# A change to a kernel

A Trainium2 kernel in raw Bass for eight cores. Each change is traced through the code before it is run; then its result is given, and at the end why.

## The inputs

From the reference program:

~~~python
kernel_name = 'mk_seq_postln_d1_jaxref_1024_b21275'
def setup_inputs(seed: int = 0):
    np.random.seed(seed)
    _w = jnp.asarray
    def _L0_attn_setup():
        import jax, jax.numpy as jnp
        import numpy as np
        B, S, D, K = (4, 4096, 1024, 64)
        key = jax.random.key(seed)
        kx, kq, kk, kv, ko = jax.random.split(key, 5)
        scale = 1.0 / np.sqrt(D)
        return {'x': jax.random.normal(kx, (B, S, D), dtype=jnp.float32), 'Wq': jax.random.uniform(kq, (K, D), dtype=jnp.float32, minval=-scale, maxval=scale), 'Wk': jax.random.uniform(kk, (K, D), dtype=jnp.float32, minval=-scale, maxval=scale), 'Wv': jax.random.uniform(kv, (K, D), dtype=jnp.float32, minval=-scale, maxval=scale), 'Wo': jax.random.uniform(ko, (D, K), dtype=jnp.float32, minval=-1.0 / np.sqrt(K), maxval=1.0 / np.sqrt(K))}
    _L0_attn_in = _L0_attn_setup()
    def _L0_ffn_setup():
        import jax, jax.numpy as jnp
        import numpy as np
        B, S, H, E, K, F = (4, 2048, 1024, 8, 512, 4096)
        key = jax.random.key(seed)
        k0, k1, k2, k3 = jax.random.split(key, 4)
        sc = lambda d: 1.0 / np.sqrt(d).astype(np.float32)
        return {'x': jax.random.normal(k0, (B, S, H), jnp.float32), 'Wg': jax.random.normal(k1, (E, H), jnp.float32) * sc(H), 'W1': jax.random.normal(k2, (E, H, F), jnp.float32) * sc(H), 'b1': jnp.zeros((E, F), jnp.float32), 'W2': jax.random.normal(k3, (E, F, H), jnp.float32) * sc(F), 'b2': jnp.zeros((E, H), jnp.float32)}
    _L0_ffn_in = _L0_ffn_setup()
    _d = {
        "L0_attn_x": _L0_attn_in["x"],
        "L0_attn_Wq": _L0_attn_in["Wq"],
        "L0_attn_Wk": _L0_attn_in["Wk"],
        "L0_attn_Wv": _L0_attn_in["Wv"],
        "L0_attn_Wo": _L0_attn_in["Wo"],
        "L0_ffn_Wg": _L0_ffn_in["Wg"],
        "L0_ffn_W1": _L0_ffn_in["W1"],
        "L0_ffn_b1": _L0_ffn_in["b1"],
        "L0_ffn_W2": _L0_ffn_in["W2"],
        "L0_ffn_b2": _L0_ffn_in["b2"],
    }
    _x0 = _d["L0_attn_x"]
    _d["L0_attn_x"] = jax.random.normal(jax.random.fold_in(jax.random.key(seed), 1), (8, 2048, 1024), dtype=_x0.dtype)
    del _x0
    return _d
~~~

## The kernel

This version passes the check below. Parts that the changes do not touch are left out, as marked.

~~~python
import numpy as np
import ml_dtypes
import concourse.bass as bass
import concourse.mybir as mybir
from concourse.bass_utils import run_bass_kernel_spmd
from contextlib import ExitStack
F32 = mybir.dt.float32
BF16 = mybir.dt.bfloat16
I32 = mybir.dt.int32
AF = mybir.ActivationFunctionType
ALU = mybir.AluOpType
IOA = bass.IndirectOffsetOnAxis
AX = mybir.AxisListType.X
S = 2048
D = 1024
HT = 8
E = 8
F = 4096
FT = 32
QD = 64
KSEL = 512
NCH = S // 128
NG = 4
NS = KSEL // 128
EPS = 1e-5
ROUNDS = 10
RING = 14
NPC = 16
T_FFN = FT + 2 * (3 + NS)
V_FFN = 2 * NS
S_ORDER = [[0, 1, 2, 3], [2, 3, 0, 1]]
AM_OFF = [0, 512, 896, 1152]
EARLY = 6
def piece_done(gi):
    e, k = divmod(gi, NPC)
    if k < 8:
        return e * T_FFN + 4 * (k + 1)
    hh, q = divmod(k - 8, 4)
    base = e * T_FFN + FT + hh * (3 + NS)
    return base + (q + 1 if q < 3 else 3 + NS)
def out_done(e, hh, i):
    return e * T_FFN + FT + hh * (3 + NS) + 3 + i + 1
def build_program():
    nc = bass.Bass("TRN2", target_bir_lowering=False)
    def din(name, shape, dt=F32):
        return nc.dram_tensor(name, shape, dt, kind="ExternalInput").ap()
# ... lines 47 to 55 left out
    b2_d = din("b2", [E, D])
# ... lines 57 to 59 left out
    out_d = nc.dram_tensor("out", [S, D], F32, kind="ExternalOutput").ap()
    x1acc = nc.dram_tensor("x1acc", [S, D], F32, kind="Internal").ap()
    x1bf = nc.dram_tensor("x1bf", [S, D], BF16, kind="Internal").ap()
    with ExitStack() as st_:
        def sb(name, shape, dt=F32):
            return st_.enter_context(nc.sbuf_tensor(name, shape, dt))
        def sem(name):
            return st_.enter_context(nc.semaphore(name))
        big0 = sb("big0", [128, FT * 512], BF16)
        ring = sb("ring", [128, RING, 4096], BF16)
        exT2 = [sb(f"exT{i}", [128, HT * KSEL], BF16) for i in range(2)]
        exg = sb("exg", [128, NS, D], BF16)
        outsb = sb("outsb", [128, NS, D], F32)
        pick_a = sb("pick_a", [128, NCH, 128], BF16)
        def h1T(k_):
            return big0[:, k_ * KSEL:(k_ + 1) * KSEL]
        slot = [ring[:, i, :].rearrange("p (j f) -> p j f", j=HT) for i in range(RING)]
# ... lines 77 to 79 left out
        def two_slots(i):
            return ring[:, i:i + 2, :].rearrange("p s f -> p (s f)").bitcast(F32)
        xn = [outsb[:]] + [two_slots(i).rearrange("p (c d) -> p c d", d=D)
                           for i in (8, 10, 12)]
        x2 = ring[:, 2:10, :].rearrange("p s f -> p (s f)").bitcast(F32).rearrange(
            "p (c d) -> p c d", d=D)
        xsel = [t.bitcast(F32).rearrange("p (c d) -> p c d", d=D)
                for t in (exg[:].rearrange("p s d -> p (s d)"), exT2[0][:])]
        pre_f = two_slots(6)
        wkvq_f = pre_f[:, 0:1536]
        woT_f = pre_f[0:QD, 1536:2560]
# ... lines 91 to 117 left out
        ones_b = sb("ones_b", [1, 128], BF16)
# ... lines 119 to 156 left out
        G2 = [sb(f"G{i}", [128, NS]) for i in range(2)]
        idx2 = [sb(f"idx{i}", [128, NS], I32) for i in range(2)]
        b1f = sb("b1f", [128, E, FT])
        b2bf2 = [sb(f"b2bf{i}", [1, D], BF16) for i in range(2)]
        cb = sb("cb_s", [128, 1060], BF16)
        cf = sb("cf_s", [128, 128])
        cns = sb("cns", [128, 2])
# ... lines 164 to 167 left out
        before = cb[:, 768:896]
# ... lines 169 to 171 left out
        C_EPS = cns[:, 0:1]
        C_NEG = cns[0:QD, 1:2]
# ... lines 174 to 184 left out
        bank = [st_.enter_context(nc.psum_tensor(f"bank{i}", [128, 512], F32))
# ... lines 186 to 197 left out
        PS4 = [bank[2], bank[3], bank[0], bank[1]]
# ... lines 199 to 205 left out
        s_xn = [sem(f"s_xn{g}") for g in range(NG)]
# ... lines 207 to 219 left out
        s_q = sem("s_q")
        s_gx = sem("s_gx")
# ... lines 222 to 236 left out
        s_del = sem("s_del")
# ... lines 238 to 245 left out
        s_sm = sem("s_sm")
        s_norm = sem("s_norm")
        s_x1b = sem("s_x1b")
        s_x1st = sem("s_x1st")
        s_probT = sem("s_probT")
        s_cnt = sem("s_cnt")
        s_sum = sem("s_sum")
# ... lines 253 to 260 left out
        s_ext = sem("s_ext")
        s_exe = sem("s_exe")
        s_wld = [sem(f"s_wld{i}") for i in range(RING)]
        s_b2p = [sem("s_b2a"), sem("s_b2b")]
        s_tffn = sem("s_tffn")
        s_vffn = sem("s_vffn")
        s_affn = sem("s_affn")
        s_gsc = sem("s_gsc")
# ... lines 269 to 272 left out
        s_shift2 = sem("s_shift2")
        s_norm2 = sem("s_norm2")
        s_ost = sem("s_ost")
        s_xsel = sem("s_xsel")
        s_fvar = sem("s_fvar")
        s_fln = sem("s_fln")
        s_frstd = sem("s_frstd")
# ... lines 280 to 285 left out
        def _(sync):
            def load_xT(g):
                if g >= 2:
                    sync.wait_ge(s_gx, g - 1)
                sync.dma_start(out=xTf[g % 2].rearrange("p k t -> p (k t)"),
                               in_=xT_d[g]).then_inc(s_xT[g], 16)
            def load_xn(g):
                sync.dma_start(
                    out=xn[g],
                    in_=x_d[512 * g:512 * (g + 1), :].rearrange("(c p) d -> p c d", p=128),
                ).then_inc(s_xn[g], 16)
            sync.dma_start(out=wg_f.rearrange("p k e -> p (k e)"),
                           in_=wg_d).then_inc(s_wg, 16)
            sync.dma_start(out=wkvq_f, in_=wkvq_d).then_inc(s_wkvq, 16)
            for h, s_half in ((0, s_xT[0]), (1, s_xTh)):
                sync.dma_start(
                    out=xTf[0][:, 4 * h:4 * h + 4, :].rearrange("p k t -> p (k t)"),
                    in_=xT_d[0, :, 2048 * h:2048 * (h + 1)]).then_inc(s_half, 16)
            sync.dma_start(out=cb[:], in_=cb_d).then_inc(s_cst, 16)
            sync.dma_start(out=woN_f.rearrange("p k m -> p (k m)"),
                           in_=woN_d).then_inc(s_woN, 16)
            load_xT(1)
            sync.dma_start(out=woT_f, in_=woT_d).then_inc(s_woT, 16)
            sync.dma_start(out=cf[:], in_=cf_d).then_inc(s_cst, 16)
            load_xn(0)
            load_xT(2)
            load_xn(1)
            load_xT(3)
            load_xn(2)
            load_xn(3)
            for g in range(NG):
                sync.wait_ge(s_norm, 4 * (g + 1))
                sync.dma_start(
                    out=x1acc[512 * g:512 * (g + 1), :].rearrange("(c p) d -> p c d", p=128),
                    in_=xn[g]).then_inc(s_x1st, 16)
            sync.wait_ge(s_gsc, 16 * NS * (E - 1))
            for c in range(NCH):
                if c % 2 == 0:
                    sync.wait_ge(s_tffn, piece_done((E - 1) * NPC + 2 + c // 2))
                sync.dma_start(out=x2[:, c, :],
                               in_=x1acc[128 * c:128 * (c + 1), :]).then_inc(s_x2ld[c], 16)
            for c in range(NCH):
                sync.wait_ge(s_norm2, c + 1)
                sync.dma_start(out=out_d[128 * c:128 * (c + 1), :],
                               in_=x2[:, c, :]).then_inc(s_ost, 16)
            sync.wait_ge(s_ost, 16 * NCH)
        @block.gpsimd
        def _(gpsimd):
            def wload(gi):
                e, k = divmod(gi, NPC)
                if gi >= RING:
                    gpsimd.wait_ge(s_tffn, piece_done(gi - RING))
                src = w1_d[e, k] if k < 8 else w2_d[e, (k - 8) // 4, (k - 8) % 4]
                gpsimd.dma_start(out=ring[:, gi % RING, :],
                                 in_=src).then_inc(s_wld[gi % RING], 16)
            def gathers(e):
                gpsimd.wait_ge(s_idx, e + 1)
                if e > 0:
                    gpsimd.wait_ge(s_ext, NS * e)
                for sN in range(NS):
                    gpsimd.indirect_dma_start(
                        exg[:, sN, :], None,
                        x1bf, IOA(idx2[e % 2][:, sN:sN + 1], 0),
                    ).then_inc(s_gat, 16)
            def b2load(e):
                if e >= 2:
                    gpsimd.wait_ge(s_tffn, out_done(e - 2, 1, NS - 1))
                gpsimd.dma_start(out=b2bf2[e % 2][:],
                                 in_=b2_d[e:e + 1, :]).then_inc(s_b2p[e % 2], 16)
            def scatter_adds(e):
                if e > 0:
                    gpsimd.wait_ge(s_gsc, 16 * NS * e)
                gpsimd.wait_ge(s_vffn, e * V_FFN + V_FFN)
                for sN in range(NS):
                    gpsimd.indirect_dma_start(
                        x1acc, IOA(idx2[e % 2][:, sN:sN + 1], 0),
                        outsb[:, sN, :], None,
                        compute_op=ALU.add,
                    ).then_inc(s_gsc, 16)
            gpsimd.wait_ge(s_woT, 16)
            gpsimd.tensor_copy(woT_b, woT_f).then_inc(s_woTb, 1)
            b2load(0)
            b2load(1)
            def cast_hi(g):
                gpsimd.wait_ge(s_xT[g], 16)
                gpsimd.wait_ge(s_xTc, g)
                if g >= 2:
                    gpsimd.wait_ge(s_q, g - 1)
                gpsimd.tensor_copy(xTb[g % 2][:, 4:8, :],
                                   xTf[g % 2][:, 4:8, :]).then_inc(s_xTc, 1)
            def norm(g):
                gpsimd.wait_ge(s_nmr, g + 1)
                for c in range(4 * g, 4 * g + 4):
                    gpsimd.tensor_scalar(xn[g][:, c % 4, :], xn[g][:, c % 4, :],
                                         rstd1[:, c:c + 1], nmr1[:, c:c + 1],
                                         ALU.mult, ALU.add).then_inc(s_norm, 1)
                gpsimd.wait_ge(s_norm, 4 * (g + 1))
                gpsimd.dma_start(
                    out=x1bf[512 * g:512 * (g + 1), :].rearrange("(c p) d -> p c d", p=128),
                    in_=xn[g]).then_inc(s_x1b, 16)
            cast_hi(1)
            cast_hi(2)
            norm(0)
            cast_hi(3)
            norm(1)
            gpsimd.wait_ge(s_xn[3], 16)
            wload(0)
            wload(1)
            norm(2)
            wload(2)
            wload(3)
            norm(3)
            wload(4)
            wload(5)
            gpsimd.wait_ge(s_x1b, 16 * NG)
            gathers(0)
            wload(6)
            wload(7)
            gpsimd.wait_ge(s_x1st, 16 * NG)
            for gi in range(8, RING):
                wload(gi)
            for gi in range(RING, E * NPC):
                e, k = divmod(gi - RING, NPC)
                wload(gi)
                if k == 0 and e > 0:
                    scatter_adds(e - 1)
                if k == 3 and e + 1 < E:
                    gathers(e + 1)
                if k == 12 and e + 2 < E:
                    b2load(e + 2)
            gpsimd.wait_ge(s_ext, NS * E)
            gpsimd.wait_ge(s_gsc, 16 * NS * (E - 1))
            for sN in range(NS):
                gpsimd.indirect_dma_start(
                    xsel[sN // 2][:, sN % 2, :], None,
                    x1acc, IOA(idx2[(E - 1) % 2][:, sN:sN + 1], 0),
                ).then_inc(s_xsel, 16)
            gpsimd.wait_ge(s_ost, 16 * NCH)
            for i in range(NS):
                sN = S_ORDER[1][i]
# ... lines 426 to 432 left out
        def _(tensor):
            def mm_kv(g, lo, hi):
                for kt in range(lo, hi):
                    mm = tensor.matmul(bank[0][:], wkvq_b[:, kt, 0:128], xTb[g % 2][:, kt, :],
                                       start=False, stop=(kt == HT - 1))
                return mm
            def mm_q(g, lo, hi):
                for kt in range(lo, hi):
                    mm = tensor.matmul(bank[1][0:QD, :], wkvq_b[:, kt, 128:192],
                                       xTb[g % 2][:, kt, :],
                                       start=False, stop=(kt == HT - 1))
                return mm
            def bias_kv():
                tensor.matmul(bank[0][:], kbias[:], one_row[:], start=True, stop=False)
            def bias_q():
                tensor.matmul(bank[1][0:QD, :], ones_b[0:1, 0:QD], one_row[:],
                              start=True, stop=False)
            def t_kv(g):
                tensor.wait_ge(s_feat, 2 * g - 1)
                tensor.wait_ge(s_vb, g)
                if g >= 2:
                    tensor.wait_ge(s_x1p, 4 * (g - 2) + 1)
                bias_kv()
                tensor.wait_ge(s_xTb, g + 1)
                mm_kv(g, 0, 4)
                tensor.wait_ge(s_xTc, g + 1)
                mm_kv(g, 4, HT).then_inc(s_kv, 1)
            def t_q(g):
                tensor.wait_ge(s_feat, 2 * g)
                bias_q()
                mm_q(g, 0, HT).then_inc(s_q, 1)
            def t_gate(g):
                if g > 0:
                    tensor.wait_ge(s_part, g)
                    tensor.wait_ge(s_amb, 4 * g)
                for kt in range(HT):
                    for c in range(4):
                        mm = tensor.matmul(gx_ps[32 * c:32 * (c + 1), :], wg_c[:, kt, :],
                                           xTf[g % 2][:, kt, 128 * c:128 * (c + 1)],
                                           start=(kt == 0), stop=(kt == HT - 1))
                mm.then_inc(s_gx, 1)
            def t_am(g):
                tensor.wait_ge(s_feat, 2 * g + 2)
# ... lines 476 to 479 left out
                for c in range(4):
                    mm = tensor.transpose(kvt_ps[:, 128 * c:128 * (c + 1)],
                                          KVb[:, 128 * c:128 * (c + 1)], identb)
                mm.then_inc(s_kvt, 1)
                for j in range(4):
                    mm = tensor.matmul(am_ps[j], KVb[0:QD, 128 * j:128 * (j + 1)],
# ... lines 486 to 506 left out
            def t_gd(g):
                if g + 1 < NG:
                    tensor.wait_ge(s_feat, 2 * g + 4)
                tensor.wait_ge(s_part, g + 1)
                tensor.transpose(xt_ps, part[g % 2], identf)
                tensor.wait_ge(s_numf, g + 1)
                for c in range(4):
                    mm = tensor.matmul(gd_ps[:, c, :], num_f[:, 128 * c:128 * (c + 1)], gw_e[:],
                                       start=True, stop=True)
                mm.then_inc(s_gd, 1)
            def t_delta(g, c, b):
                tensor.matmul(bank[b][:], num_b[:, 128 * c:128 * (c + 1)],
                              woT_b[:, 0:512], start=True, stop=True)
                tensor.matmul(bank[b + 1][:], num_b[:, 128 * c:128 * (c + 1)],
                              woT_b[:, 512:1024], start=True, stop=True).then_inc(s_del, 1)
# ... lines 522 to 536 left out
            for kt in range(HT):
                mm = tensor.matmul(gw_ps, woN_f[:, kt, :], wg_c[:, kt, 0:E],
                                   start=(kt == 0), stop=(kt == HT - 1))
            mm.then_inc(s_gw, 1)
            tensor.wait_ge(s_cst, 32)
            t_am(0)
# ... lines 543 to 572 left out
            for r in range(ROUNDS):
                tensor.wait_ge(s_cnt, r + 1)
                tensor.matmul(bank[3][:, 0:8], same, cnt[:],
                              start=True, stop=True).then_inc(s_sum, 1)
            tensor.wait_ge(s_tot, 1)
            tensor.matmul(bank[3][:, 0:2], before, tot[:], start=True, stop=True)
            tensor.matmul(bank[3][:, 2:4], same, tot[:],
                          start=True, stop=True).then_inc(s_base, 1)
            tensor.wait_ge(s_slot, 1)
            tensor.transpose(bank[2][:, 0:128], slot_t, identf).then_inc(s_slotT, 1)
            def t_dispatch(e):
                tensor.wait_ge(s_pick, e + 1)
                for c in range(NCH):
                    mm = tensor.matmul(ps_gd, pick_a[:, c, :],
                                       pay[:, c, :, :].rearrange("p s v -> p (s v)"),
                                       start=(c == 0), stop=(c == NCH - 1))
                mm.then_inc(s_disp, 1)
            def t_exT(e, sN):
                if sN == 0:
                    tensor.wait_ge(s_gat, 16 * NS * (e + 1))
                if NS * e + sN >= 2:
                    tensor.wait_ge(s_exe, NS * e + sN - 1)
                for kt in range(HT):
                    mm = tensor.transpose(ps_ex[sN % 2][:, 128 * kt:128 * (kt + 1)],
                                          exg[:, sN, 128 * kt:128 * (kt + 1)], identb)
                mm.then_inc(s_ext, 1)
            t_dispatch(0)
            for sN in range(NS):
                t_exT(0, sN)
            for e in range(E):
                AB = e * FT
                VB = e * V_FFN
                tensor.wait_ge(s_exe, NS * (e + 1))
                for g8 in range(8):
                    if g8 == 2 and e + 1 < E:
                        t_dispatch(e + 1)
                    gi = e * NPC + g8
                    tensor.wait_ge(s_wld[gi % RING], 16 * (gi // RING + 1))
                    for jj in range(4):
                        kk = g8 * 4 + jj
                        if AB + kk - 1 > 0:
                            tensor.wait_ge(s_affn, AB + kk - 1)
                        if kk < 2 and e > 0:
                            tensor.wait_ge(s_vffn, VB - 4 + kk + 1)
                        for kt in range(HT):
                            mm = tensor.matmul(bank[kk % 2][:],
                                               slot[gi % RING][:, kt, 128 * jj:128 * (jj + 1)],
                                               exT2[e % 2][:, kt * KSEL:(kt + 1) * KSEL],
                                               start=(kt == 0), stop=(kt == HT - 1))
                        mm.then_inc(s_tffn, 1)
                tensor.wait_ge(s_b2p[e % 2], 16 * (e // 2 + 1))
                if e > 0:
                    tensor.wait_ge(s_vffn, VB)
                for hh in range(2):
                    for q in range(4):
                        gi = e * NPC + 8 + 4 * hh + q
                        tensor.wait_ge(s_wld[gi % RING], 16 * (gi // RING + 1))
                        if hh == 0:
                            tensor.wait_ge(s_affn, AB + 8 * (q + 1))
                        for i in range(NS):
# ... lines 633 to 635 left out
                            if hh == 1 and q == 0:
                                tensor.wait_ge(s_vffn, VB + sN + 1)
                            for f in range(8):
                                mm = tensor.matmul(PS4[sN][:],
                                                   h1T(8 * q + f)[:, 128 * sN:128 * (sN + 1)],
                                                   slot[gi % RING][:, f, :],
                                                   start=(q == 0 and f == 0), stop=False)
                            if q == 3:
                                mm = tensor.matmul(PS4[sN][:], ones_b[:],
                                                   b2bf2[e % 2][0:1, 512 * hh:512 * (hh + 1)],
                                                   start=False, stop=True)
                                mm.then_inc(s_tffn, 1)
                        if q < 3:
                            mm.then_inc(s_tffn, 1)
                        if hh == 1 and e + 1 < E:
                            t_exT(e + 1, q)
        @block.vector
        def _(vector):
            vcnt = [0]
            def vg(ins):
                ins.then_inc(s_vself, 1)
                vcnt[0] += 1
                vector.wait_ge(s_vself, vcnt[0])
            def cast_lo(g):
                vector.wait_ge(s_xT[g], 16)
                if g >= 2:
                    vector.wait_ge(s_q, g - 1)
                vector.tensor_copy(xTb[g % 2][:, 0:4, :],
                                   xTf[g % 2][:, 0:4, :]).then_inc(s_xTb, 1)
            def feats(g):
                vector.wait_ge(s_exp, 2 * g + 1)
                if g > 0:
                    vector.wait_ge(s_am, g)
                vector.scalar_tensor_tensor(KVb[0:QD, :], exp_k, 1.0, bank[0][0:QD, :],
                                            ALU.min, ALU.max).then_inc(s_feat, 1)
                vector.wait_ge(s_exp, 2 * g + 2)
                vector.scalar_tensor_tensor(Qb[g % 2], exp_q, 1.0, bank[1][0:QD, :],
                                            ALU.min, ALU.max).then_inc(s_feat, 1)
            def stats_a(g):
                cs = slice(4 * g, 4 * g + 4)
                vg(vector.tensor_tensor(mean1[:, cs], sums[:, cs, 0], sums[:, cs, 1], ALU.add))
                vg(vector.tensor_scalar_mul(mean1[:, cs], mean1[:, cs], 1.0 / D))
                vg(vector.tensor_tensor(msq1[:, cs], mean1[:, cs], mean1[:, cs], ALU.mult))
                vector.wait_ge(s_sq, 4 * g + 4)
                vector.scalar_tensor_tensor(var1[:, cs], ssq[:, cs], 1.0 / D, msq1[:, cs],
                                            ALU.mult, ALU.subtract).then_inc(s_var, 1)
            def stats_b(g):
                cs = slice(4 * g, 4 * g + 4)
                vector.wait_ge(s_rstd, g + 1)
                vector.scalar_tensor_tensor(nmr1[:, cs], mean1[:, cs], -1.0, rstd1[:, cs],
                                            ALU.mult, ALU.mult).then_inc(s_nmr, 1)
                vg(vector.tensor_tensor(
                    lg[:, cs, :], lgx[:, cs, :],
# ... lines 689 to 694 left out
            def stats_c(g):
                cs = slice(4 * g, 4 * g + 4)
                vector.wait_ge(s_esm, g + 1)
                vg(vector.reduce_sum(esum[:, cs].unsqueeze(2), e_sb[:, cs, :], AX))
                vg(vector.reciprocal(erec[:, cs], esum[:, cs]))
                vector.tensor_tensor(
                    sm_sb[:, cs, :], e_sb[:, cs, :],
                    erec[:, cs].unsqueeze(2).broadcast_to((128, 4, E)),
                    ALU.mult).then_inc(s_sm, 1)
            vector.memset(one_row[:], 1.0)
            vector.memset(ones_b[:], 1.0)
# ... lines 706 to 717 left out
            def masks(g):
                vector.wait_ge(s_am, g + 1)
                for j in range(4):
                    n = 128 * (4 - j)
                    vector.tensor_tensor(amb[:, AM_OFF[j]:AM_OFF[j] + n],
                                         am_ps[j], cmask[:, 0:n],
                                         ALU.mult).then_inc(s_amb, 1)
            def x_plus_attn(g, c, b):
                cc = 4 * g + c
                vector.wait_ge(s_del, cc + 1)
                vector.scalar_tensor_tensor(
                    xn[g][:, c, 0:512], bank[b][:], rden[:, cc:cc + 1],
                    xn[g][:, c, 0:512], ALU.mult, ALU.add,
                    accum_out=sums[:, cc, 0:1])
                vector.scalar_tensor_tensor(
                    xn[g][:, c, 512:1024], bank[b + 1][:], rden[:, cc:cc + 1],
                    xn[g][:, c, 512:1024], ALU.mult, ALU.add,
                    accum_out=sums[:, cc, 1:2]).then_inc(s_x1p, 1)
# ... lines 736 to 830 left out
            vector.scalar_tensor_tensor(slot_t, gt, 4096.0, eq,
                                        ALU.add, ALU.add).then_inc(s_slot, 1)
            vg(vector.tensor_copy(gsplit[:, :, :, 1], gres))
            vg(vector.tensor_tensor(gsplit[:, :, :, 2], gres, gsplit[:, :, :, 1],
# ... lines 835 to 843 left out
            def picks(e):
                if e > 0:
                    vector.wait_ge(s_disp, e)
                vector.tensor_tensor(
                    pick_a[:],
                    slot_a[:, :, e].unsqueeze(2).broadcast_to((128, NCH, 128)),
                    iota_s[:, 0:128].unsqueeze(1).broadcast_to((128, NCH, 128)),
                    ALU.is_equal)
                vg(vector.tensor_tensor(
                    pick_b[:],
                    slot_b[:, :, e].unsqueeze(2).broadcast_to((128, NCH, NS)),
                    iota_s[:, 128:128 + NS].unsqueeze(1).broadcast_to((128, NCH, NS)),
                    ALU.is_equal))
                vector.tensor_tensor(
                    pay[:, :, :, 0:2],
                    pick_b[:].unsqueeze(3).broadcast_to((128, NCH, NS, 2)),
                    ids_sb.unsqueeze(2).broadcast_to((128, NCH, NS, 2)),
                    ALU.mult)
                vector.tensor_tensor(
                    pay[:, :, :, 2:5],
                    pick_b[:].unsqueeze(3).broadcast_to((128, NCH, NS, 3)),
                    gsplit[:, :, e, :].unsqueeze(2).broadcast_to((128, NCH, NS, 3)),
                    ALU.mult).then_inc(s_pick, 1)
            def slots_of(e):
                if e >= 2:
                    vector.wait_ge(s_gsc, 16 * NS * (e - 1))
                vector.wait_ge(s_disp, e + 1)
                vg(vector.tensor_copy(dg[:].rearrange("p s v -> p (s v)"), ps_gd))
                vector.scalar_tensor_tensor(idx2[e % 2][:], dg[:, :, 1], 128.0,
                                            dg[:, :, 0], ALU.mult,
                                            ALU.add).then_inc(s_idx, 1)
                vg(vector.tensor_tensor(gsum[:], dg[:, :, 2], dg[:, :, 3], ALU.add))
                vg(vector.tensor_tensor(G2[e % 2][:], gsum[:], dg[:, :, 4], ALU.add))
            picks(0)
            slots_of(0)
            for e in range(E - 1):
                picks(e + 1)
                slots_of(e + 1)
                for hh in range(2):
                    for i in range(NS):
                        sN = S_ORDER[hh][i]
                        if hh == 0 and i == 0 and e > 0:
                            vector.wait_ge(s_gsc, 16 * NS * e)
                        vector.wait_ge(s_tffn, out_done(e, hh, i))
                        vector.tensor_scalar(outsb[:, sN, 512 * hh:512 * (hh + 1)],
                                             PS4[sN][:], G2[e % 2][:, sN:sN + 1],
                                             None, ALU.mult).then_inc(s_vffn, 1)
            def stats2(c):
                vector.wait_ge(s_x2ld[c], 16)
                vector.bn_stats(half_st[:, c, 0:6], x2[:, c, 0:512])
                vg(vector.bn_stats(half_st[:, c, 6:12], x2[:, c, 512:1024]))
                vector.bn_aggr(mv[:, c, :], half_st[:, c, :]).then_inc(s_var2, 1)
            def shift_of(c):
                vector.wait_ge(s_rstd2, c + 1)
                vector.scalar_tensor_tensor(shift2[:, c:c + 1], mv[:, c, 0:1], -1.0,
                                            rstd2[:, c:c + 1], ALU.mult,
                                            ALU.mult).then_inc(s_shift2, 1)
            def last_half(hh, i):
                e = E - 1
                sN = S_ORDER[hh][i]
                hs = slice(512 * hh, 512 * (hh + 1))
                vector.wait_ge(s_tffn, out_done(e, hh, i))
                vector.scalar_tensor_tensor(outsb[:, sN, hs], PS4[sN][:],
                                            G2[e % 2][:, sN:sN + 1],
                                            xsel[sN // 2][:, sN % 2, hs],
                                            ALU.mult, ALU.add).then_inc(s_vffn, 1)
                vector.wait_ge(s_vffn, e * V_FFN + NS * hh + i + 1)
                vg(vector.bn_stats(fin_st[:, sN, 6 * hh:6 * hh + 6], outsb[:, sN, hs]))
            EARLY_CH = 12
            stats2(0)
            for c in range(EARLY_CH):
                stats2(c + 1)
                shift_of(c)
            vector.wait_ge(s_xsel, 16 * NS)
            for i in range(NS):
                last_half(0, i)
            for c in range(EARLY_CH, NCH):
# ... lines 921 to 923 left out
            def fin_var(i):
                sN = S_ORDER[1][i]
                last_half(1, i)
                vector.bn_aggr(fin_mv[:, sN, :], fin_st[:, sN, :]).then_inc(s_fvar, 1)
            fin_var(0)
            for i in range(NS):
# ... lines 930 to 933 left out
                vector.scalar_tensor_tensor(fin_shift[:, sN:sN + 1], fin_mv[:, sN, 0:1], -1.0,
                                            fin_rstd[:, sN:sN + 1], ALU.mult,
                                            ALU.mult).then_inc(s_fshift, 1)
        @block.scalar
        def _(scalar):
# ... lines 939 to 942 left out
            def exp_kv(g):
                scalar.wait_ge(s_kv, g + 1)
                if g > 0:
                    scalar.wait_ge(s_feat, 2 * g)
                scalar.activation(exp_k, bank[0][0:QD, :], AF.Exp,
                                  bias=C_NEG).then_inc(s_exp, 1)
                if g > 0:
                    scalar.wait_ge(s_am, g)
                scalar.activation(KVb[QD:128, :], bank[0][QD:128, :],
                                  AF.Copy).then_inc(s_vb, 1)
            def exp_of_q(g):
                scalar.wait_ge(s_q, g + 1)
                scalar.activation(exp_q, bank[1][0:QD, :], AF.Exp,
                                  bias=C_NEG).then_inc(s_exp, 1)
            def parts(g):
                scalar.wait_ge(s_gx, g + 1)
                if g >= 2:
                    scalar.wait_ge(s_gd, g - 1)
                scalar.activation(part[g % 2], gx_ps, AF.Copy).then_inc(s_part, 1)
            def squares(g, c):
                cc = 4 * g + c
                scalar.wait_ge(s_x1p, cc + 1)
                if cc > 0:
                    scalar.wait_ge(s_sq, cc)
                scalar.activation(sq_scr[:], xn[g][:, c, :], AF.Square,
                                  accum_out=ssq[:, cc:cc + 1]).then_inc(s_sq, 1)
            def rstd_of_x1(g):
                cs = slice(4 * g, 4 * g + 4)
                scalar.wait_ge(s_var, g + 1)
                scalar.activation(ln1[:, cs], var1[:, cs], AF.Ln,
                                  bias=C_EPS).then_inc(s_ln, 1)
                scalar.wait_ge(s_ln, g + 1)
                scalar.activation(rstd1[:, cs], ln1[:, cs], AF.Exp,
                                  scale=-0.5).then_inc(s_rstd, 1)
            def e_soft(g):
                cs = slice(4 * g, 4 * g + 4)
                scalar.wait_ge(s_lgm, g + 1)
                scalar.activation(e_sb[:, cs, :], lg[:, cs, :], AF.Exp).then_inc(s_esm, 1)
# ... lines 981 to 1017 left out
            def a_exT(e):
                for sN in range(NS):
                    scalar.wait_ge(s_ext, NS * e + sN + 1)
                    scalar.activation(
                        exT2[e % 2][:].rearrange("p (k s) -> p k s", k=HT)[
                            :, :, 128 * sN:128 * (sN + 1)],
                        ps_ex[sN % 2].rearrange("p (k s) -> p k s", k=HT),
                        AF.Copy).then_inc(s_exe, 1)
# ... lines 1026 to 1034 left out
            def rstd_of(c):
                scalar.wait_ge(s_var2, c + 1)
                scalar.activation(lnv[:, c:c + 1], mv[:, c, 1:2], AF.Ln,
                                  bias=C_EPS).then_inc(s_ln2, 1)
                scalar.wait_ge(s_ln2, c + 1)
                scalar.activation(rstd2[:, c:c + 1], lnv[:, c:c + 1], AF.Exp,
                                  scale=-0.5).then_inc(s_rstd2, 1)
# ... lines 1042 to 1049 left out
            def fin_rstd_of(i):
                sN = S_ORDER[1][i]
                scalar.wait_ge(s_fvar, i + 1)
                scalar.activation(fin_ln[:, sN:sN + 1], fin_mv[:, sN, 1:2], AF.Ln,
                                  bias=C_EPS).then_inc(s_fln, 1)
                scalar.wait_ge(s_fln, i + 1)
                scalar.activation(fin_rstd[:, sN:sN + 1], fin_ln[:, sN:sN + 1], AF.Exp,
                                  scale=-0.5).then_inc(s_frstd, 1)
# ... lines 1058 to 1065 left out
def _consts():
# ... lines 1067 to 1071 left out
    before = same & (i[:, None] // E < i[None, :] // E)
    t = i[:, None] + 128 * np.arange(NCH)[None, :]
    ids = np.stack([t % 128, t // 128], axis=-1).reshape(128, NCH * 2)
    iota = np.tile(np.concatenate([i, np.arange(NS)])[None, :], (128, 1))
# ... lines 1076 to 1078 left out
    step = np.tile(step.reshape(1, 8 * ROUNDS), (128, 1)).astype(np.int32)
    return dict(cb=cb, cf=cf, step=step)
def _rows_by_tile(w):
    n, m = w.shape
    return np.ascontiguousarray(
        w.reshape(n // 128, 128, m).transpose(1, 0, 2)).reshape(128, -1)
def _w1_tiles(w1):
    w = np.asarray(w1).reshape(E, 8, 128, 8, 512)
    return np.ascontiguousarray(w.transpose(0, 3, 2, 1, 4)).reshape(E, 8, 128, 4096)
def _w2_tiles(w2):
    w = np.asarray(w2).reshape(E, 4, 8, 128, 2, 512)
    return np.ascontiguousarray(w.transpose(0, 4, 1, 3, 2, 5)).reshape(E, 2, 4, 128, 4096)
def kernel(L0_attn_x, L0_attn_Wq, L0_attn_Wk, L0_attn_Wv, L0_attn_Wo,
           L0_ffn_Wg, L0_ffn_W1, L0_ffn_b1, L0_ffn_W2, L0_ffn_b2):
    x = np.asarray(L0_attn_x)
    B = x.shape[0]
# ... lines 1095 to 1118 left out
~~~

## The check

Each version is built for the chip and then run in the instruction-level simulator with its race detector on. The run must end, and the outputs must be finite and agree with the reference within bounds. A version can fail by a data race, a semaphore race, a deadlock, NaN or inf, wrong values, a read of memory that it has not written, or a refusal by the build. The simulator fills memory that was never written with NaN and refuses most reads of bytes that still belong to an earlier tile.

## Change 1, to the kernel above

~~~diff
--- before.py
+++ after.py
@@ -81,10 +81,10 @@
             return ring[:, i:i + 2, :].rearrange("p s f -> p (s f)").bitcast(F32)
         xn = [outsb[:]] + [two_slots(i).rearrange("p (c d) -> p c d", d=D)
                            for i in (8, 10, 12)]
+        x1b = [t.rearrange("p (c d) -> p c d", d=D)
+               for t in (big0[:, 0:4096], big0[:, 4096:8192], exT2[0][:], exT2[1][:])]
         x2 = ring[:, 2:10, :].rearrange("p s f -> p (s f)").bitcast(F32).rearrange(
             "p (c d) -> p c d", d=D)
-        xsel = [t.bitcast(F32).rearrange("p (c d) -> p c d", d=D)
-                for t in (exg[:].rearrange("p s d -> p (s d)"), exT2[0][:])]
         pre_f = two_slots(6)
         wkvq_f = pre_f[:, 0:1536]
         woT_f = pre_f[0:QD, 1536:2560]
@@ -157,7 +157,8 @@
         G2 = [sb(f"G{i}", [128, NS]) for i in range(2)]
         idx2 = [sb(f"idx{i}", [128, NS], I32) for i in range(2)]
         b1f = sb("b1f", [128, E, FT])
-        b2bf2 = [sb(f"b2bf{i}", [1, D], BF16) for i in range(2)]
+        b2bf = sb("b2bf", [1, D], BF16)
+        b2bc = sb("b2bc", [128, D], BF16)
         cb = sb("cb_s", [128, 1060], BF16)
         cf = sb("cf_s", [128, 128])
         cns = sb("cns", [128, 2])
@@ -246,6 +247,7 @@
         s_sm = sem("s_sm")
         s_norm = sem("s_norm")
         s_x1b = sem("s_x1b")
+        s_nb = sem("s_nb")
         s_x1st = sem("s_x1st")
         s_probT = sem("s_probT")
         s_cnt = sem("s_cnt")
@@ -261,7 +263,10 @@
         s_ext = sem("s_ext")
         s_exe = sem("s_exe")
         s_wld = [sem(f"s_wld{i}") for i in range(RING)]
-        s_b2p = [sem("s_b2a"), sem("s_b2b")]
+        s_b2p = sem("s_b2p")
+        s_b2m = sem("s_b2m")
+        s_b2c = sem("s_b2c")
+        s_b2v = sem("s_b2v")
         s_tffn = sem("s_tffn")
         s_vffn = sem("s_vffn")
         s_affn = sem("s_affn")
@@ -273,7 +278,7 @@
         s_shift2 = sem("s_shift2")
         s_norm2 = sem("s_norm2")
         s_ost = sem("s_ost")
-        s_xsel = sem("s_xsel")
+        s_rows = sem("s_rows")
         s_fvar = sem("s_fvar")
         s_fln = sem("s_fln")
         s_frstd = sem("s_frstd")
@@ -318,6 +323,10 @@
                 sync.dma_start(
                     out=x1acc[512 * g:512 * (g + 1), :].rearrange("(c p) d -> p c d", p=128),
                     in_=xn[g]).then_inc(s_x1st, 16)
+                sync.wait_ge(s_nb, 4 * (g + 1))
+                sync.dma_start(
+                    out=x1bf[512 * g:512 * (g + 1), :].rearrange("(c p) d -> p c d", p=128),
+                    in_=x1b[g]).then_inc(s_x1b, 16)
             sync.wait_ge(s_gsc, 16 * NS * (E - 1))
             for c in range(NCH):
                 if c % 2 == 0:
@@ -348,24 +357,29 @@
                         x1bf, IOA(idx2[e % 2][:, sN:sN + 1], 0),
                     ).then_inc(s_gat, 16)
             def b2load(e):
-                if e >= 2:
-                    gpsimd.wait_ge(s_tffn, out_done(e - 2, 1, NS - 1))
-                gpsimd.dma_start(out=b2bf2[e % 2][:],
-                                 in_=b2_d[e:e + 1, :]).then_inc(s_b2p[e % 2], 16)
-            def scatter_adds(e):
+                if e > 0:
+                    gpsimd.wait_ge(s_b2m, 2 * e)
+                gpsimd.dma_start(out=b2bf[:], in_=b2_d[e:e + 1, :]).then_inc(s_b2p, 16)
+            def row_loads(e):
                 if e > 0:
                     gpsimd.wait_ge(s_gsc, 16 * NS * e)
+                else:
+                    gpsimd.wait_ge(s_x1st, 16 * NG)
+                for sN in range(NS):
+                    gpsimd.indirect_dma_start(
+                        outsb[:, sN, :], None,
+                        x1acc, IOA(idx2[e % 2][:, sN:sN + 1], 0),
+                    ).then_inc(s_rows, 16)
+            def row_stores(e):
                 gpsimd.wait_ge(s_vffn, e * V_FFN + V_FFN)
                 for sN in range(NS):
                     gpsimd.indirect_dma_start(
                         x1acc, IOA(idx2[e % 2][:, sN:sN + 1], 0),
                         outsb[:, sN, :], None,
-                        compute_op=ALU.add,
                     ).then_inc(s_gsc, 16)
             gpsimd.wait_ge(s_woT, 16)
             gpsimd.tensor_copy(woT_b, woT_f).then_inc(s_woTb, 1)
             b2load(0)
-            b2load(1)
             def cast_hi(g):
                 gpsimd.wait_ge(s_xT[g], 16)
                 gpsimd.wait_ge(s_xTc, g)
@@ -379,47 +393,48 @@
                     gpsimd.tensor_scalar(xn[g][:, c % 4, :], xn[g][:, c % 4, :],
                                          rstd1[:, c:c + 1], nmr1[:, c:c + 1],
                                          ALU.mult, ALU.add).then_inc(s_norm, 1)
+                if g < 2:
+                    gpsimd.wait_ge(s_gx, 3)
+                else:
+                    gpsimd.wait_ge(s_q, g + 1)
                 gpsimd.wait_ge(s_norm, 4 * (g + 1))
-                gpsimd.dma_start(
-                    out=x1bf[512 * g:512 * (g + 1), :].rearrange("(c p) d -> p c d", p=128),
-                    in_=xn[g]).then_inc(s_x1b, 16)
+                for c in range(4):
+                    gpsimd.tensor_copy(x1b[g][:, c, :], xn[g][:, c, :]).then_inc(s_nb, 1)
             cast_hi(1)
             cast_hi(2)
+            cast_hi(3)
+            gpsimd.wait_ge(s_xn[3], 16)
+            for gi in range(4):
+                wload(gi)
             norm(0)
-            cast_hi(3)
             norm(1)
-            gpsimd.wait_ge(s_xn[3], 16)
-            wload(0)
-            wload(1)
             norm(2)
-            wload(2)
-            wload(3)
-            norm(3)
+            gpsimd.wait_ge(s_del, 4 * NG)
             wload(4)
             wload(5)
+            gpsimd.wait_ge(s_x1st, 32)
+            wload(8)
+            wload(9)
+            norm(3)
             gpsimd.wait_ge(s_x1b, 16 * NG)
             gathers(0)
             wload(6)
             wload(7)
             gpsimd.wait_ge(s_x1st, 16 * NG)
-            for gi in range(8, RING):
+            for gi in range(10, RING):
                 wload(gi)
             for gi in range(RING, E * NPC):
                 e, k = divmod(gi - RING, NPC)
                 wload(gi)
                 if k == 0 and e > 0:
-                    scatter_adds(e - 1)
+                    row_stores(e - 1)
+                if k == 6 and e < E - 1:
+                    row_loads(e)
                 if k == 3 and e + 1 < E:
                     gathers(e + 1)
-                if k == 12 and e + 2 < E:
-                    b2load(e + 2)
-            gpsimd.wait_ge(s_ext, NS * E)
-            gpsimd.wait_ge(s_gsc, 16 * NS * (E - 1))
-            for sN in range(NS):
-                gpsimd.indirect_dma_start(
-                    xsel[sN // 2][:, sN % 2, :], None,
-                    x1acc, IOA(idx2[(E - 1) % 2][:, sN:sN + 1], 0),
-                ).then_inc(s_xsel, 16)
+                if k == 8 and e + 1 < E:
+                    b2load(e + 1)
+            row_loads(E - 1)
             gpsimd.wait_ge(s_ost, 16 * NCH)
             for i in range(NS):
                 sN = S_ORDER[1][i]
@@ -596,6 +611,27 @@
                     mm = tensor.transpose(ps_ex[sN % 2][:, 128 * kt:128 * (kt + 1)],
                                           exg[:, sN, 128 * kt:128 * (kt + 1)], identb)
                 mm.then_inc(s_ext, 1)
+            def t_b2(e, hh):
+                tensor.wait_ge(s_b2p, 16 * (e + 1))
+                if 2 * e + hh > 0:
+                    tensor.wait_ge(s_b2c, 2 * e + hh)
+                tensor.matmul(bank[7][:], ones_b[:], b2bf[0:1, 512 * hh:512 * (hh + 1)],
+                              start=True, stop=True).then_inc(s_b2m, 1)
+            def t_last_half():
+                e = E - 1
+                for i in range(NS):
+                    sN = S_ORDER[1][i]
+                    tensor.wait_ge(s_vffn, e * V_FFN + sN + 1)
+                    for q in range(4):
+                        gi = e * NPC + 12 + q
+                        tensor.wait_ge(s_wld[gi % RING], 16 * (gi // RING + 1))
+                        for f in range(8):
+                            mm = tensor.matmul(PS4[sN][:],
+                                               h1T(8 * q + f)[:, 128 * sN:128 * (sN + 1)],
+                                               slot[gi % RING][:, f, :],
+                                               start=(q == 0 and f == 0),
+                                               stop=(q == 3 and f == 7))
+                    mm.then_inc(s_tffn, 4 if i == 0 else 1)
             t_dispatch(0)
             for sN in range(NS):
                 t_exT(0, sN)
@@ -606,6 +642,8 @@
                 for g8 in range(8):
                     if g8 == 2 and e + 1 < E:
                         t_dispatch(e + 1)
+                    if g8 == 3 or g8 == 5:
+                        t_b2(e, (g8 - 3) // 2)
                     gi = e * NPC + g8
                     tensor.wait_ge(s_wld[gi % RING], 16 * (gi // RING + 1))
                     for jj in range(4):
@@ -620,10 +658,12 @@
                                                exT2[e % 2][:, kt * KSEL:(kt + 1) * KSEL],
                                                start=(kt == 0), stop=(kt == HT - 1))
                         mm.then_inc(s_tffn, 1)
-                tensor.wait_ge(s_b2p[e % 2], 16 * (e // 2 + 1))
                 if e > 0:
                     tensor.wait_ge(s_vffn, VB)
                 for hh in range(2):
+                    if e == E - 1 and hh == 1:
+                        t_last_half()
+                        continue
                     for q in range(4):
                         gi = e * NPC + 8 + 4 * hh + q
                         tensor.wait_ge(s_wld[gi % RING], 16 * (gi // RING + 1))
@@ -639,16 +679,16 @@
                                 mm = tensor.matmul(PS4[sN][:],
                                                    h1T(8 * q + f)[:, 128 * sN:128 * (sN + 1)],
                                                    slot[gi % RING][:, f, :],
-                                                   start=(q == 0 and f == 0), stop=False)
+                                                   start=(q == 0 and f == 0),
+                                                   stop=(q == 3 and f == 7))
                             if q == 3:
-                                mm = tensor.matmul(PS4[sN][:], ones_b[:],
-                                                   b2bf2[e % 2][0:1, 512 * hh:512 * (hh + 1)],
-                                                   start=False, stop=True)
                                 mm.then_inc(s_tffn, 1)
                         if q < 3:
                             mm.then_inc(s_tffn, 1)
-                        if hh == 1 and e + 1 < E:
-                            t_exT(e + 1, q)
+                        if e + 1 < E and hh == 0 and q == 3:
+                            t_exT(e + 1, 0)
+                        if e + 1 < E and hh == 1 and q < 3:
+                            t_exT(e + 1, q + 1)
         @block.vector
         def _(vector):
             vcnt = [0]
@@ -874,20 +914,34 @@
                                             ALU.add).then_inc(s_idx, 1)
                 vg(vector.tensor_tensor(gsum[:], dg[:, :, 2], dg[:, :, 3], ALU.add))
                 vg(vector.tensor_tensor(G2[e % 2][:], gsum[:], dg[:, :, 4], ALU.add))
+            def b2_copy(e):
+                for hh in range(2):
+                    hs = slice(512 * hh, 512 * (hh + 1))
+                    vector.wait_ge(s_b2m, 2 * e + hh + 1)
+                    vector.tensor_copy(b2bc[:, hs], bank[7][:]).then_inc(s_b2c, 1)
+            def b2_fill(e):
+                vector.wait_ge(s_b2c, 2 * e + 2)
+                vector.wait_ge(s_rows, 16 * NS * (e + 1))
+                for sN in range(NS):
+                    vector.scalar_tensor_tensor(outsb[:, sN, :], b2bc[:],
+                                                G2[e % 2][:, sN:sN + 1], outsb[:, sN, :],
+                                                ALU.mult, ALU.add).then_inc(s_b2v, 1)
             picks(0)
             slots_of(0)
             for e in range(E - 1):
                 picks(e + 1)
+                b2_copy(e)
                 slots_of(e + 1)
+                b2_fill(e)
+                vector.wait_ge(s_b2v, NS * (e + 1))
                 for hh in range(2):
                     for i in range(NS):
                         sN = S_ORDER[hh][i]
-                        if hh == 0 and i == 0 and e > 0:
-                            vector.wait_ge(s_gsc, 16 * NS * e)
+                        hs = slice(512 * hh, 512 * (hh + 1))
                         vector.wait_ge(s_tffn, out_done(e, hh, i))
-                        vector.tensor_scalar(outsb[:, sN, 512 * hh:512 * (hh + 1)],
-                                             PS4[sN][:], G2[e % 2][:, sN:sN + 1],
-                                             None, ALU.mult).then_inc(s_vffn, 1)
+                        vector.scalar_tensor_tensor(outsb[:, sN, hs], PS4[sN][:],
+                                                    G2[e % 2][:, sN:sN + 1], outsb[:, sN, hs],
+                                                    ALU.mult, ALU.add).then_inc(s_vffn, 1)
             def stats2(c):
                 vector.wait_ge(s_x2ld[c], 16)
                 vector.bn_stats(half_st[:, c, 0:6], x2[:, c, 0:512])
@@ -905,16 +959,18 @@
                 vector.wait_ge(s_tffn, out_done(e, hh, i))
                 vector.scalar_tensor_tensor(outsb[:, sN, hs], PS4[sN][:],
                                             G2[e % 2][:, sN:sN + 1],
-                                            xsel[sN // 2][:, sN % 2, hs],
+                                            outsb[:, sN, hs],
                                             ALU.mult, ALU.add).then_inc(s_vffn, 1)
                 vector.wait_ge(s_vffn, e * V_FFN + NS * hh + i + 1)
                 vg(vector.bn_stats(fin_st[:, sN, 6 * hh:6 * hh + 6], outsb[:, sN, hs]))
-            EARLY_CH = 12
+            EARLY_CH = 8
+            b2_copy(E - 1)
+            b2_fill(E - 1)
             stats2(0)
             for c in range(EARLY_CH):
                 stats2(c + 1)
                 shift_of(c)
-            vector.wait_ge(s_xsel, 16 * NS)
+            vector.wait_ge(s_b2v, NS * E)
             for i in range(NS):
                 last_half(0, i)
             for c in range(EARLY_CH, NCH):
~~~

### Trace

1. The diff in order.
 - Views: `x1b` (big0 0:4096 and 4096:8192, exT2[0], exT2[1]) is added; `xsel` goes.
 - SBUF: two b2 rows become `b2bf` plus `b2bc`.
 - Semaphores: `s_nb`, `s_b2m`, `s_b2c`, `s_b2v` and `s_rows` are new; `s_b2p` becomes one; `s_xsel` goes.
 - Sync: stores x1bf from `x1b` after each x1acc store.
 - GpSimd: `b2load` now waits on `s_b2m`; `row_loads` and `row_stores` replace the accumulating scatter; `norm` makes bf16 copies; early `wload`s move, with a new `s_x1st` wait of 32.
 - Tensor: `t_b2` in bank 7, `t_last_half`, earlier `t_exT`.
 - Vector: `b2_copy`, `b2_fill`, accumulation onto outsb, `EARLY_CH = 8`.

2. Space: two [1, 1024] bf16 rows cost 2 × 2048 bytes per partition. `b2bf` and `b2bc` cost the same 4096, and `x1b` is only views. No growth.

3. Does `x1b` trample live bytes? Copies for g=2 and g=3 wait `s_q >= g + 1`, 3 and 4, so the q matmuls of that group, issued after its kv matmuls, are done if exT2 held xTb. Copies for g=0,1 wait `s_gx >= 3`, after the gate matmuls of group 2. The aliases sit in lines 77 to 79, which are left out, so whether `cast_lo(2)` is also ordered cannot be settled. Later readers are clear: `gathers(0)` waits `s_x1b >= 64`, all four stores complete, and `t_exT`, `a_exT` and the first h1 writes follow the gathers.

4. Startup order on GpSimd. `cast_hi(3)` now precedes `norm(0)`; it needs `s_q >= 2` and xT group 3, whose load needs `s_gx >= 2`. Nothing printed in that chain needs a norm. `wload(0..3)` moves before the norms; what else occupies slots 0 to 5 is left out. `wload(4)` waits `s_del >= 16`, all sixteen deltas, which do not need `norm(3)`. No cycle appears.

5. `wload(8)` and `wload(9)` overwrite slots 8 and 9, which are xn[1]. Readers of xn[1] are the GpSimd copy into `x1b[1]` and the sync store to x1acc. The copy is followed by `norm(2)`, which waits `s_norm >= 12`; per the Trainium skill's TensorE page, GpSimd is FIFO per Q7, and completion needs all eight cores, so a completed `norm(2)` scalar op implies the earlier copies ended. The store relies solely on `gpsimd.wait_ge(s_x1st, 32)`.

6. Can 32 on `s_x1st` come from something other than stores 0 and 1? Sync's trips are:
 - g=0: wait `s_norm` 4, store +16, wait `s_nb` 4, x1bf store.
 - g=1: wait `s_norm` 8, store +16, wait `s_nb` 8, x1bf store.
 - g=2: wait `s_norm` 12, store +16.
 
 No line makes sync wait for an `s_x1st` completion between them. GpSimd has itself run `norm(2)`, so `s_norm` reaches 12 before its wait of 32, and `s_nb` has passed 8. Store 2 may therefore be issued while store 1 is still in flight. Nothing on GpSimd holds it back: `norm(3)` comes after the wait and withholds only store 3.

7. What the increments look like: the Trainium skill's page on DMA says each participating engine posts its own +1, that completion is not FIFO per issuing queue, and that two DMAs in flight sharing one semaphore can satisfy a wait before the earlier has landed. Here 16 from store 0, say 10 from store 1 and 6 from store 2 make 32. The wait of 32 can thus be met by different increments, and `wload(8)` may write xn[1] while store 1 still reads it. The former waits on `s_x1st` were for 64, the sum of all four stores, which had no such ambiguity. Step 5's guard therefore does not hold.

8. Could an intermediate wait order the stores? `s_nb >= 8` says GpSimd copied xn[1], not that the DMA read it. `s_x1b` is waited only at 64, later. The `s_del` wait concerns tensor. None closes it.

9. Other shared DMA counts. `s_b2p`: `b2load(e)` waits `s_b2m >= 2 * e`, reached only after tensor saw `s_b2p` 16e, so one load is in flight. `s_rows`: `row_loads(e)` waits `s_gsc >= 64 * e`, and `row_stores(e-1)` had waited for vector, which waited for the earlier rows. `s_gsc`: `row_stores(e)` waits `s_vffn` 8e+8, which lies behind the loads after stores e-1. These are total counts.

10. Expert loop for e=0: `t_b2(0,0)` at g8=3, `b2_copy` raises `s_b2c` to 1, `t_b2(0,1)` at g8=5 waits 1. `row_loads(0)` comes at gi=20, after piece_done(6)=28, and waits `s_x1st` 64. `b2_fill(0)` waits `s_b2c` 2 and `s_rows` 64, then `s_b2v` 4 guards accumulation. A middle trip, e=3: `row_stores(2)` at gi=62, `row_loads(3)` at gi=68 with `s_gsc` 192, `b2_fill(3)` with `s_rows` 256. Vector's `slots_of(4)` needs `s_gsc` 192, already issued. No circle. Whether bank 7 has other uses in this phase cannot be told from the printed lines.

11. Last expert: `row_loads(7)` follows gi=127 and waits `s_gsc` 448 from `row_stores(6)` at gi=126. In `t_last_half`, i=0 adds 4, giving out_done(7,1,0); later i add 1 each. Its bank waits use `sN + 1`, the hh=0 evacuation of that same bank, since that half's order is 0,1,2,3. Slots are 12, 13, 0, 1, clear of x2's 2 to 9. `t_exT(e+1, 0)` moves to hh=0, q=3 and the others to hh=1, q=0..2, still four per expert.

12. Weighing: arithmetic and waits of the expert loop hold. The printed fault is the partial wait `s_x1st >= 32`, which store 2 can help satisfy; the dependent overwrite of slots 8 and 9 follows from the same hole, but the ambiguous wait is met first. The unseen aliases in steps 3 and 4 come second. The forecast is a semaphore race, with some doubt over whether the detector treats the sync queue's stores as ordered.

Verdict before the run: it fails with a semaphore race (chance of passing: 23 in 100).

### Result

The version failed with a semaphore race.

~~~text
SemaphoreRace: Pool (I-194) waits for semaphore $157 s_x1st >= 32, which can be met by SP (I-64) (incremented it to 16), SP (I-68) (incremented it to 32) and also by SP (I-68) (incremented it to 32), SP (I-72) (incremented it to 48): on hardware the wait may pass after either.
~~~

## Trying a fix

Steps 6 and 7 found this fault. Pool (I-194) is the wait of 32 before `wload(8)`; SP (I-64), (I-68) and (I-72) are x1acc stores 0, 1 and 2. Store 2 must be ordered after the completions of stores 0 and 1.

~~~diff
--- before.py
+++ after.py
@@ -321,4 +321,6 @@
             for g in range(NG):
                 sync.wait_ge(s_norm, 4 * (g + 1))
+                if g == 2:
+                    sync.wait_ge(s_x1st, 32)
                 sync.dma_start(
                     out=x1acc[512 * g:512 * (g + 1), :].rearrange("(c p) d -> p c d", p=128),
~~~

Sync issues store 2 only after both earlier stores have delivered 32, so I-72 cannot stand in for I-68 and slots 8 and 9 are free when GpSimd passes. The new wait depends only on stores already issued, so it adds no cycle, and it adds no SBUF or semaphore. The doubt is a data race hidden so far in the unseen aliases of big0, exT2 and ring slots 0 to 5, or in bank 7. Chance of passing: 81 in 100.

The patched version passed the check.

The run confirms that with SP's wait of 32 before store 2 no race is reported, and that the doubt about a hidden data race did not come true in the simulator; the patched version was not run on a chip. The patch cures the fault. The sentence before the patch is stricter than the rule: store 2 could also be ordered after GpSimd's wait of 32 instead of after the completions of stores 0 and 1. The patch gives up the overlap of store 2, and of what sync issues after it, with stores 0 and 1. No other printed place needs mending.

## Why change 1 failed

The Trainium skill's DMA page gives the rule: each engine posts its own +1, and DMAs in flight on one semaphore can fill a count early. The earlier kernel also shared `s_x1st`, but waited only for `16 * NG` = 64, the total of all four stores, which no later store can help reach. By that page a run on the chip could go wrong: weights could land in xn[1] while store 1 still reads it, putting wrong rows in x1acc (not run).

The trace in hindsight. The forecast of the trace was right. Steps 5 to 7 decided it, and step 8 rightly finds no other line that orders the stores. Step 5's list of xn[1] readers leaves out `x_plus_attn`, `squares` and the `tensor_scalar` of `norm(1)`; the first two end before `norm(1)` passes its wait on `s_nmr`, and the third comes before the copy, so the guard it looks for is unchanged. The rule that completion needs all eight cores stands on the GPSIMD page, not on the TensorE page that step 5 names. The result settles step 12's doubt: the checker does not treat successive SP stores as completing in order. Steps 3 and 4 rested on left-out alias lines, and step 10 left open whether bank 7 has unprinted uses. The patched version keeps those `x1b` copies, early loads and `t_b2` matmuls, so the simulator accepts them there; that settles nothing about the chip.

To carry over. When a change adds a wait for part of a total on a semaphore shared by several DMAs, check whether a later DMA can be in flight by then; if so, hold the later DMA until the wanted ones have landed or until the wait has passed, give each DMA its own semaphore, or wait for the full total.
